# A change to a kernel

A Trainium2 kernel in Tile for eight cores. Each change is traced through the code before it is run; then its result is given, and at the end why.

## The inputs

From the reference program:

~~~python
kernel_name = 'mk_adj_preln_d4_adj_r2_5a9217'
~~~

The reference program's inputs, by name, type and shape, before any split over the cores:

~~~text
x: bfloat16 [2048, 128]
adj: bfloat16 [2048, 2048]
L0_gnn_weight: bfloat16 [128, 128]
L0_gnn_att_weight: bfloat16 [4, 64]
L2_gnn_W: bfloat16 [3, 128, 128]
L3_gnn_W: bfloat16 [128, 128]
L3_gnn_a: bfloat16 [1, 256]
~~~

## The kernel

This version passes the check below.

~~~python
from concourse import mybir
import concourse.bass as bass
from concourse.masks import make_identity
BF = mybir.dt.bfloat16
F32 = mybir.dt.float32
OP = mybir.AluOpType
ACTF = mybir.ActivationFunctionType
AX = mybir.AxisListType
GROUPS = [list(range(8))]
H = 4
EPS = 1e-5
NW0, NW1, NW2A, NW2, NW3, NW4A, NW4, NW5A, NW5 = 6, 3, 3, 6, 9, 3, 6, 3, 8
DHELP = (1, 3, 5, 7)
def input_shard_spec():
    return {"x": (("core_a", "core_b", "hbm"), None)}
def kernel(tc, ins, outs):
    nc = tc.nc
    x, adj = ins["x"], ins["adj"]
    out = outs[0]
    nc.scalar.preload_act_table_set("natural_log_exp_and_others")
    PE, DVE, ACT = mybir.EngineType.PE, mybir.EngineType.DVE, mybir.EngineType.Activation
    with tc.sbuf_pool(name="sb", bufs=1) as sb, tc.sbuf_pool(name="wk", bufs=2) as wk, \
            tc.psum_pool(name="ps", bufs=1) as ps, tc.manual_schedule(engines={PE, DVE, ACT}):
        def psbig():
            return ps.tile([128, 2, 512], F32, name="pbig", tag="big", bufs=2)
        def psmm(shape, dt=F32):
            return ps.tile(shape, dt, name="pmm", tag="mm", bufs=2)
        def behind(ld, trig):
            tc.add_manual_dep(ld.ins, trig.ins.name, mybir.DependencyInfo(mybir.DependencyClass.Sync, mybir.DependencyReason.DATA),
                              reason="load behind the send")
        xb = sb.tile([128, 2, 128], BF, name="xb")
        nc.sync.dma_start(out=xb[:], in_=x[:, :].rearrange("(p t) f -> p t f", t=2))
        wext = sb.tile([128, 136], BF, name="wext")
        nc.scalar.dma_start(out=wext[:, 0:128], in_=ins["L0_gnn_weight"][:, :])
        attb = sb.tile([128, 4, 2, 32], BF, name="attb")
        nc.scalar.dma_start(out=attb[:].rearrange("p h s o -> p (h s o)"),
                            in_=ins["L0_gnn_att_weight"][:, :].rearrange("(u h) o -> u (h o)", u=1).to_broadcast([128, 256]))
        pid = nc.sync.partition_id()
        arow = sb.tile([128, 2, 2048], BF, name="arow")
        arv = adj[bass.ds(pid * 256, 256), :].rearrange("(p t) j -> p t j", t=2)
        for q in range(4):
            nc.sync.dma_start(out=arow[:, :, q * 512:(q + 1) * 512], in_=arv[:, :, q * 512:(q + 1) * 512])
        epst = sb.tile([128, 2], F32, name="epst")
        nc.vector.memset(epst[:, 0:1], EPS)
        nc.vector.memset(epst[:, 1:2], 1e-30)
        ones = sb.tile([128, 128], BF, name="ones")
        nc.vector.memset(ones[:], 1.0)
        ident = sb.tile([128, 128], BF, name="ident")
        make_identity(nc, ident[:])
        identf = sb.tile([128, 128], F32, name="identf")
        make_identity(nc, identf[:])
        def ln_a(src, t, st, mv):
            nc.vector.bn_stats(out=st[:, t], in_=src[:, t])
            nc.vector.bn_aggr(out=mv[:, t], in_=st[:, t])
        def ln_tiles(src, dst, ts):
            st = wk.tile([128, 2, 6], F32, name="st")
            mv = wk.tile([128, 2, 2], F32, name="mv")
            ls = wk.tile([128, 2], F32, name="ls")
            rs = wk.tile([128, 2], F32, name="rs")
            xc = wk.tile([128, 2, 128], F32, name="xc")
            lo, hi = ts[0], ts[-1] + 1
            for t in ts:
                nc.vector.bn_stats(out=st[:, t], in_=src[:, t])
            for t in ts:
                nc.vector.bn_aggr(out=mv[:, t], in_=st[:, t])
            nc.scalar.activation(ls[:, lo:hi], mv[:, lo:hi, 1], ACTF.Ln, bias=epst[:, 0:1])
            nc.scalar.activation(rs[:, lo:hi], ls[:, lo:hi], ACTF.Exp, scale=-0.5)
            for t in ts:
                nc.vector.tensor_scalar(out=xc[:, t], in0=src[:, t], scalar1=mv[:, t, 0:1], scalar2=0.0,
                                        op0=OP.subtract, op1=OP.max)
            for t in ts:
                nc.vector.tensor_scalar_mul(dst[:, t], xc[:, t], rs[:, t:t + 1])
        def allgather(every, mine):
            m = mine if len(mine.shape) == 2 else mine.rearrange("p a b -> p (a b)")
            with tc.collective(replica_groups=GROUPS, shared_outs=[every], sems=1) as cc:
                (recv,) = cc.sems
                inc = cc.remote_dma_broadcast_einops(every, m, remote_sem=recv, repeat="R p f -> S p R f")
                cc.wait_inc(recv, inc, acquire=[every])
                return cc.last_trigger
        def transpose2(src, dst):
            pt = psmm([128, 2, 128], BF)
            for t in range(2):
                nc.tensor.transpose(pt[:, t], src[:, t], ident[:])
            nc.vector.tensor_copy(dst[:], pt[:])
        def warm(n):
            pw_ = psbig()
            for _ in range(n):
                nc.tensor.matmul(pw_[:, 0], ident[:], at[:, 0].rearrange("p a b -> p (a b)"), start=True, stop=True,
                                 skip_group_check=True)
        h0 = sb.tile([128, 2, 128], BF, name="h0")
        ln_tiles(xb, h0, (0, 1))
        wa = sb.tile([128, 2, 4], F32, name="wa")
        tmp = wk.tile([128, 2, 4, 32], F32, name="watmp", bufs=1)
        nc.vector.tensor_tensor(out=tmp[:], in0=wext[:, 0:128].rearrange("p (h o) -> p h o", h=4).unsqueeze(1).to_broadcast([128, 2, 4, 32]),
                                in1=attb[:].rearrange("p h s o -> p s h o"), op=OP.mult)
        nc.vector.tensor_reduce(out=wa[:], in_=tmp[:], axis=AX.X, op=OP.add)
        nc.vector.tensor_copy(wext[:, 128:136], wa[:].rearrange("p s h -> p (s h)"))
        warep = sb.tile([128, 4, 128], BF, name="warep")
        nc.gpsimd.tensor_copy(warep[:], wa[:, 0].unsqueeze(2).to_broadcast([128, 4, 128]))
        paya = sb.tile([128, 10], F32, name="paya")
        h0T = sb.tile([128, 2, 128], BF, name="h0T")
        pt0 = psmm([128, 2, 128], BF)
        for t in range(2):
            nc.tensor.transpose(pt0[:, t], h0[:, t], ident[:])
        nc.scalar.activation(h0T[:], pt0[:], ACTF.Copy, accum_out=paya[:, 9:10])
        pwh = psmm([128, 2, 136])
        for t in range(2):
            nc.tensor.matmul(pwh[:, t], h0T[:, t], wext[:], start=(t == 0), stop=(t == 1), skip_group_check=True)
        nc.vector.tensor_copy(paya[:, 0:8].rearrange("p (t h) -> p t h", t=2), pwh[:, :, 132:136])
        nc.vector.tensor_reduce(out=paya[:, 8:9], in_=pwh[:, :, 128:136], axis=AX.XY, op=OP.max, apply_absolute_value=True)
        eva = sb.tile([128, 8, 10], F32, name="eva")
        allgather(eva[:], paya[:])
        pc = sb.tile([128, 2, 8], F32, name="pc")
        nc.vector.tensor_copy(pc[:], pwh[:, :, 128:136])
        payb = sb.tile([128, 396], BF, name="payb")
        payD = payb[:, 0:264].rearrange("p (t h o) -> p t h o", t=2, h=4)
        payC = payb[:, 264:396].rearrange("p (h o) -> p h o", h=4)
        ec = sb.tile([128, 3, 4], F32, name="ec")
        nc.scalar.activation(ec[:, 0:2], pc[:, :, 4:8], ACTF.Exp, scale=0.2)
        nc.scalar.activation(ec[:, 2], pc[:, 1, 4:8], ACTF.Exp)
        nc.scalar.copy(payD[:, :, :, 32], ec[:, 0:2])
        nc.scalar.copy(payC[:, :, 32], ec[:, 2])
        whv = pwh[:, :, 0:128].rearrange("p t (h o) -> p t h o", h=4)
        nc.vector.tensor_tensor(out=payD[:, :, :, 0:32], in0=whv, in1=ec[:, 0:2].unsqueeze(3).to_broadcast([128, 2, 4, 32]), op=OP.mult)
        nc.vector.tensor_tensor(out=payC[:, :, 0:32], in0=whv[:, 1], in1=ec[:, 2].unsqueeze(2).to_broadcast([128, 4, 32]), op=OP.mult)
        evb = sb.tile([128, 8, 396], BF, name="evb")
        trigb = allgather(evb[:], payb[:])
        rrow = sb.tile([128, 4, 256], BF, name="rrow")
        for hp in range(2):
            prr = psmm([128, 2, 256])
            for hh in range(2):
                nc.tensor.matmul(prr[:, hh], warep[:, hp * 2 + hh], h0T[:].rearrange("p t f -> p (t f)"),
                                 start=(hh == 0), stop=(hh == 1), skip_group_check=True)
            nc.scalar.activation(rrow[:, hp * 2:hp * 2 + 2], prr[:], ACTF.Exp, scale=0.8)
        at = sb.tile([128, 8, 2, 256], BF, name="at")
        mt = sb.tile([128, 8, 2, 256], BF, name="mt")
        mrow = sb.tile([128, 2, 2048], BF, name="mrow")
        diag = sb.tile([128, 2, 4, 128], BF, name="diag")
        for r in range(8):
            pt = psmm([128, 2, 256], BF)
            for tj in range(2):
                for t in range(2):
                    nc.tensor.transpose(pt[:, tj, t * 128:(t + 1) * 128],
                                        arow[:, t, r * 256 + tj:(r + 1) * 256:2], ident[:])
            if r % 2:
                nc.scalar.copy(at[:, r], pt[:])
            else:
                nc.vector.tensor_copy(at[:, r], pt[:])
            if r % 2 == 0:
                q = r // 2
                nc.vector.tensor_scalar(out=mrow[:, :, q * 512:(q + 1) * 512], in0=arow[:, :, q * 512:(q + 1) * 512],
                                        scalar1=0.0, scalar2=None, op0=OP.is_gt)
            if r in (2, 4):
                t = r // 2 - 1
                nc.vector.tensor_tensor(out=diag[:, t], in0=rrow[:, :, t * 128:(t + 1) * 128],
                                        in1=ident[:].unsqueeze(1).to_broadcast([128, 4, 128]), op=OP.mult)
            if r % 2:
                nc.vector.tensor_scalar(out=mt[:, r - 1:r + 1], in0=at[:, r - 1:r + 1], scalar1=0.0, scalar2=None, op0=OP.is_gt)
        gg = sb.tile([128, 8, 4], F32, name="gg")
        gn = sb.tile([128, 8, 4], F32, name="gn")
        nc.scalar.activation(gg[:], eva[:, :, 0:4], ACTF.Exp, scale=0.8)
        nc.scalar.activation(gn[:], eva[:, :, 4:8], ACTF.Exp, scale=-0.8)
        nc.vector.tensor_scalar(out=gn[:], in0=gn[:], scalar1=-1.0, scalar2=None, op0=OP.mult)
        pat = [ps.tile([128, 4, 96], F32, name=f"pat{t}", tag=f"acc{t}") for t in range(2)]
        pbs, ems, eas = {}, {}, {}
        def dg(R):
            pbs[R] = psbig()
            for t in range(2):
                nc.tensor.matmul(pbs[R][:, t], mrow[:, t, R * 256 + 1:(R + 1) * 256:2], diag[:, t].rearrange("p h i -> p (h i)"),
                                 start=True, stop=True, skip_group_check=True)
        def relu(R):
            ea = wk.tile([128, 4, 2, 128], BF, name="ea", bufs=3)
            eas[R] = ea
            for h in range(4):
                src = pbs[R][:, :, h * 128:(h + 1) * 128]
                if h == 3 and R in DHELP:
                    nc.vector.tensor_scalar(out=ea[:, h], in0=src, scalar1=gn[:, R, h:h + 1], scalar2=0.0, op0=OP.add, op1=OP.max)
                else:
                    nc.scalar.activation(ea[:, h], src, ACTF.Relu, bias=gn[:, R, h:h + 1])
        def vmask(R):
            ev = wk.tile([128, 4, 256], BF, name="ev", bufs=3)
            for h in range(4):
                nc.vector.tensor_scalar(out=ev[:, h], in0=rrow[:, h], scalar1=gg[:, R, h:h + 1], scalar2=1.0,
                                        op0=OP.mult, op1=OP.max)
            em = wk.tile([128, 4, 256], BF, name="em", bufs=3)
            ems[R] = em
            eng = nc.gpsimd if R % 2 == 0 else nc.vector
            eng.tensor_tensor(out=em[:], in0=ev[:], in1=mt[:, R, 0].unsqueeze(1).to_broadcast([128, 4, 256]), op=OP.mult)
        first = [True, True]
        def attD(R, last=False):
            for t in range(2):
                sl = slice(t * 128, (t + 1) * 128)
                for h in range(4):
                    nc.tensor.matmul(pat[t][:, h], ems[R][:, h, sl], evb[:, R, h * 33:h * 33 + 96],
                                     start=first[t] and h == 0, stop=last and h == 3, skip_group_check=True)
                first[t] = False
        def mpay(R):
            for t in range(2):
                sl = slice(t * 128, (t + 1) * 128)
                nc.tensor.matmul(pat[t][:, :, 0:33], mt[:, R, 1, sl], evb[:, R, 132:264].rearrange("p (h o) -> p h o", h=4),
                                 start=False, stop=False, skip_group_check=True)
        def attC(R):
            for t in range(2):
                for h in range(4):
                    o = 264 + h * 33 if h < 2 else 300
                    w = 264 + h * 33 - o
                    nc.tensor.matmul(pat[t][:, h] if w == 0 else pat[t][:, h, 0:33], eas[R][:, h, t],
                                     evb[:, R, o:o + 96] if w == 0 else evb[:, R, 264 + h * 33:264 + (h + 1) * 33],
                                     start=False, stop=False, skip_group_check=True)
        dg(0)
        dg(1)
        flg = sb.tile([128, 1], F32, name="flg")
        nc.vector.tensor_reduce(out=flg[:], in_=eva[:, :, 8], axis=AX.X, op=OP.max)
        vmask(0)
        vmask(1)
        for R in range(8):
            relu(R)
            if R + 2 < 8:
                vmask(R + 2)
            if R % 2 == 0:
                attD(R + 1)
                mpay(R)
                attC(R)
                if R + 2 < 8:
                    dg(R + 2)
            else:
                mpay(R)
                attC(R)
                if R + 2 < 8:
                    dg(R + 2)
                attD(R - 1, last=(R == 7))
        hs = sb.tile([128, 1], F32, name="hs")
        nc.vector.tensor_reduce(out=hs[:], in_=eva[:, :, 9], axis=AX.X, op=OP.add)
        hsr = sb.tile([128, 128], BF, name="hsr")
        nc.vector.tensor_scalar(out=hsr[:], in0=hs[:].to_broadcast([128, 128]), scalar1=1.0 / 2048.0, scalar2=None, op0=OP.mult)
        pmean = psmm([128, 128])
        nc.tensor.matmul(pmean[:], hsr[:], wext[:, 0:128], start=True, stop=True)
        warm(NW0)
        acol = sb.tile([128, 8, 2, 256], BF, name="acol")
        acv = adj[:, bass.ds(pid * 256, 256)].rearrange("(r p t) i -> p r t i", r=8, t=2)
        for r in range(8):
            behind(nc.sync.dma_start(out=acol[:, r], in_=acv[:, r]), trigb)
        w2 = sb.tile([128, 3, 128], BF, name="w2")
        behind(nc.sync.dma_start(out=w2[:], in_=ins["L2_gnn_W"][:, :, :].rearrange("k o c -> o k c")), trigb)
        w3 = sb.tile([128, 128], BF, name="w3")
        behind(nc.sync.dma_start(out=w3[:], in_=ins["L3_gnn_W"][:, :]), trigb)
        a3 = sb.tile([128, 2, 128], BF, name="a3")
        behind(nc.sync.dma_start(out=a3[:].rearrange("p s o -> p (s o)"), in_=ins["L3_gnn_a"][:, :].to_broadcast([128, 256])), trigb)
        x1 = sb.tile([128, 2, 128], F32, name="x1")
        h1 = sb.tile([128, 2, 128], BF, name="h1")
        emp = sb.tile([128, 2, 4], F32, name="emp")
        den = sb.tile([128, 2, 4], F32, name="den")
        att = sb.tile([128, 2, 4, 32], F32, name="att")
        me = sb.tile([128, 2, 128], F32, name="me")
        for t in range(2):
            nc.vector.tensor_scalar(out=emp[:, t], in0=pat[t][:, :, 32], scalar1=0.0, scalar2=None, op0=OP.is_equal)
            nc.vector.tensor_tensor(out=den[:, t], in0=pat[t][:, :, 32], in1=emp[:, t], op=OP.add)
        for t in range(2):
            nc.scalar.mul(me[:, t], pmean[:], emp[:, t, 0:1])
        nc.vector.reciprocal(den[:], den[:])
        for t in range(2):
            nc.vector.tensor_tensor(out=att[:, t], in0=pat[t][:, :, 0:32], in1=den[:, t].unsqueeze(2).to_broadcast([128, 4, 32]), op=OP.mult)
        nc.vector.tensor_add(x1[:], xb[:], att[:].rearrange("p t h o -> p t (h o)"))
        nc.vector.tensor_add(x1[:], x1[:], me[:])
        ln_tiles(x1, h1, (0, 1))
        ev1 = sb.tile([128, 8, 256], BF, name="ev1")
        allgather(ev1[:], h1[:])
        pdeg = psmm([128, 2, 96])
        for t in range(2):
            for c in range(16):
                nc.tensor.matmul(pdeg[:, t], acol[:, c // 2, c % 2, t::2], ones[:, 0:96],
                                 start=(t == 0 and c == 0), stop=(c == 15), skip_group_check=True)
        idg = sb.tile([128, 2], F32, name="idg")
        dz = sb.tile([128, 2], F32, name="dz")
        nc.vector.tensor_scalar(out=dz[:], in0=pdeg[:, :, 0], scalar1=0.0, scalar2=None, op0=OP.is_equal)
        nc.vector.tensor_add(idg[:], pdeg[:, :, 0], dz[:])
        nc.vector.reciprocal(idg[:], idg[:])
        nc.vector.tensor_scalar(out=dz[:], in0=dz[:], scalar1=-1.0, scalar2=1.0, op0=OP.mult, op1=OP.add)
        nc.vector.tensor_mul(idg[:], idg[:], dz[:])
        w2T = sb.tile([128, 3, 128], BF, name="w2T")
        pw = psmm([128, 3, 128], BF)
        for k in range(3):
            nc.tensor.transpose(pw[:, k], w2[:, k], ident[:])
        w2f = sb.tile([128, 3, 128], F32, name="w2f")
        nc.vector.tensor_copy(w2f[:], pw[:])
        nc.vector.tensor_sub(w2T[:, 0], w2f[:, 0], w2f[:, 2])
        nc.vector.tensor_copy(w2T[:, 1], w2f[:, 1])
        nc.vector.tensor_scalar_mul(w2T[:, 2], w2f[:, 2], 2.0)
        warm(NW1)
        x2 = sb.tile([128, 2, 128], F32, name="x2")
        h2 = sb.tile([128, 2, 128], BF, name="h2")
        for t in range(2):
            p1 = psmm([128, 128])
            for c in range(16):
                nc.tensor.matmul(p1[:], acol[:, c // 2, c % 2, t::2], ev1[:, c // 2, (c % 2) * 128:(c % 2 + 1) * 128],
                                 start=(c == 0), stop=(c == 15))
            nc.vector.scalar_tensor_tensor(out=x2[:, t], in0=p1[:], scalar=idg[:, t:t + 1], in1=x1[:, t],
                                           op0=OP.mult, op1=OP.add)
            ln_tiles(x2, h2, (t,))
        ev2 = sb.tile([128, 8, 256], BF, name="ev2")
        allgather(ev2[:], h2[:])
        h2T = sb.tile([128, 2, 128], BF, name="h2T")
        warm(NW2A)
        transpose2(h2, h2T)
        warm(NW2)
        w3a = sb.tile([128, 2], F32, name="w3a")
        tmp3 = wk.tile([128, 2, 128], F32, name="tmp3", bufs=1)
        nc.vector.tensor_tensor(out=tmp3[:], in0=w3[:].unsqueeze(1).to_broadcast([128, 2, 128]), in1=a3[:], op=OP.mult)
        nc.vector.tensor_reduce(out=w3a[:], in_=tmp3[:], axis=AX.X, op=OP.add)
        w3e = sb.tile([128, 130], BF, name="w3e")
        nc.vector.tensor_copy(w3e[:, 0:128], w3[:])
        nc.vector.tensor_copy(w3e[:, 128:130], w3a[:])
        w3r = sb.tile([128, 2, 128], BF, name="w3r")
        nc.vector.tensor_copy(w3r[:], w3a[:].unsqueeze(2).to_broadcast([128, 2, 128]))
        pT = psmm([128, 256])
        for c in range(16):
            nc.tensor.matmul(pT[:], ev2[:, c // 2, (c % 2) * 128:(c % 2 + 1) * 128], at[:, c // 2, c % 2],
                             start=(c == 0), stop=(c == 15))
        t1T = sb.tile([128, 2, 128], BF, name="t1T")
        nc.vector.tensor_copy(t1T[:, 0], pT[:, 0:128])
        nc.scalar.copy(t1T[:, 1], pT[:, 128:256])
        pV = psmm([128, 2, 128])
        for t in range(2):
            nc.tensor.matmul(pV[:, t], t1T[:, t], w2T[:, 2], start=(t == 0), stop=(t == 1), skip_group_check=True)
        v = sb.tile([128, 2, 128], BF, name="v")
        nc.vector.tensor_copy(v[:, 0], pV[:, 0])
        nc.scalar.copy(v[:, 1], pV[:, 1])
        ev3 = sb.tile([128, 8, 256], BF, name="ev3")
        allgather(ev3[:], v[:])
        x3 = sb.tile([128, 2, 128], F32, name="x3")
        h3 = sb.tile([128, 2, 128], BF, name="h3")
        p2 = [psmm([128, 128]) for t in range(2)]
        for t in range(2):
            nc.tensor.matmul(p2[t][:], h2T[:, t], w2T[:, 0], start=True, stop=False)
            nc.tensor.matmul(p2[t][:], t1T[:, t], w2T[:, 1], start=False, stop=False)
        warm(NW3)
        for t in range(2):
            for c in range(16):
                nc.tensor.matmul(p2[t][:], at[:, c // 2, c % 2, t * 128:(t + 1) * 128],
                                 ev3[:, c // 2, (c % 2) * 128:(c % 2 + 1) * 128], start=False, stop=(c == 15))
            nc.vector.tensor_add(x3[:, t], p2[t][:], x2[:, t])
            ln_tiles(x3, h3, (t,))
        warm(NW4A)
        h3T = sb.tile([128, 2, 128], BF, name="h3T")
        transpose2(h3, h3T)
        pay4 = sb.tile([128, 134], F32, name="pay4")
        h3Tf = h3T[:].rearrange("p t f -> p (t f)")
        prc = ps.tile([128, 2, 256], F32, name="prc", tag="acc0")
        for s in range(2):
            nc.tensor.matmul(prc[:, s], w3r[:, s], h3Tf, start=(s == 0), stop=(s == 1), skip_group_check=True)
        pxw = psmm([128, 2, 130])
        for t in range(2):
            nc.tensor.matmul(pxw[:, t], h3T[:, t], w3e[:], start=(t == 0), stop=(t == 1), skip_group_check=True)
        nc.scalar.activation(pay4[:, 0:128].bitcast(BF), prc[:, 0], ACTF.Exp, scale=0.99)
        sc4 = pay4[:, 128:134].rearrange("p (s t) -> p s t", s=3)
        nc.scalar.activation(sc4[:, 0], pxw[:, :, 129], ACTF.Exp)
        nc.scalar.activation(sc4[:, 1], pxw[:, :, 129], ACTF.Exp, scale=0.01)
        nc.scalar.activation(sc4[:, 2], pxw[:, :, 128], ACTF.Exp, scale=0.99)
        ev4 = sb.tile([128, 8, 134], F32, name="ev4")
        allgather(ev4[:], pay4[:])
        xw = sb.tile([128, 2, 128], BF, name="xw")
        nc.vector.tensor_copy(xw[:], pxw[:, :, 0:128])
        evx = sb.tile([128, 8, 256], BF, name="evx")
        allgather(evx[:], xw[:])
        qr3 = sb.tile([128, 256], BF, name="qr3")
        nc.scalar.activation(qr3[:], prc[:, 1], ACTF.Exp, scale=0.99)
        warm(NW4)
        def sc(R, k, t):
            return ev4[:, R, 128 + k * 2 + t:129 + k * 2 + t]
        DTAGS = {0: "arow", 1: "mrow", 2: "mt", 3: "acol", 4: "evb"}
        den3 = []
        g1 = [psbig() for _ in range(2)]
        brow = ev4[:].bitcast(BF)[:, :, 0:256]
        for c in range(16):
            if c % 2 == 0:
                dpair = sb.tile([128, 2, 8, 256], BF, name=f"den3_{c}", tag=DTAGS.get(c // 2, f"den3_{c}"))
            d = dpair[:, c % 2]
            den3.append(d)
            nc.vector.tensor_scalar(out=d, in0=brow, scalar1=sc(c // 2, 0, c % 2), scalar2=sc(c // 2, 1, c % 2),
                                    op0=OP.mult, op1=OP.max)
            for j in range(8):
                nc.tensor.matmul(g1[j // 4][:, (j % 4) // 2, (j % 2) * 256:(j % 2 + 1) * 256],
                                 d[:, j // 2, (j % 2) * 128:(j % 2 + 1) * 128], at[:, c // 2, c % 2],
                                 start=(c == 0 and j % 2 == 0), stop=(c == 15), skip_group_check=True)
        pY = ps.tile([128, 2, 128], F32, name="pY", tag="acc1")
        a3ts = {}
        def finish(R, pn, js):
            lo, n = js[0] * 256, len(js) * 256
            sl = slice(lo, lo + n)
            if R not in a3ts:
                a3ts[R] = wk.tile([128, 512], BF, name="a3t")
            sq = wk.tile([128, 512], F32, name="sq")
            nc.scalar.activation(sq[:, sl], pn, ACTF.Square)
            nc.scalar.activation(sq[:, sl], sq[:, sl], ACTF.Ln, bias=epst[:, 1:2])
            rc = wk.tile([128, 512], BF, name="rc")
            nc.scalar.activation(rc[:, sl], sq[:, sl], ACTF.Exp, scale=-1.0)
            dT = wk.tile([128, 2, 256], BF, name="dT")
            for tj in js:
                nc.vector.tensor_scalar(out=dT[:, tj], in0=qr3[:], scalar1=sc(R, 2, tj), scalar2=1.0, op0=OP.mult, op1=OP.max)
            dn = wk.tile([128, 512], BF, name="dn")
            nc.vector.tensor_tensor(out=dn[:, sl], in0=pn, in1=dT[:].rearrange("p a b -> p (a b)")[:, sl], op=OP.mult)
            nc.vector.tensor_tensor(out=a3ts[R][:, sl], in0=dn[:, sl], in1=rc[:, sl], op=OP.mult)
        def ymm(R, js):
            for tj in js:
                for t in range(2):
                    nc.tensor.matmul(pY[:, t], a3ts[R][:, tj * 256 + t * 128:tj * 256 + (t + 1) * 128],
                                     evx[:, R, tj * 128:(tj + 1) * 128],
                                     start=(R == 0 and tj == 0 and t == 0), stop=(R == 7 and tj == 1), skip_group_check=True)
        pns = {}
        for R in range(4, 8):
            pn = psmm([128, 2, 256])
            pns[R] = pn
            for tj in range(2):
                for c in range(16):
                    nc.tensor.matmul(pn[:, tj], den3[c][:, R, tj * 128:(tj + 1) * 128], at[:, c // 2, c % 2],
                                     start=(c == 0 and tj == 0), stop=(c == 15), skip_group_check=True)
                if R == 4 and tj == 0:
                    finish(0, g1[0][:, 0], (0, 1))
                if R == 4 and tj == 1:
                    finish(1, g1[0][:, 1], (0, 1))
                    ymm(0, (0, 1))
                if R == 5 and tj == 0:
                    finish(2, g1[1][:, 0], (0, 1))
                    ymm(1, (0, 1))
                if R == 5 and tj == 1:
                    finish(3, g1[1][:, 1], (0, 1))
                    ymm(2, (0, 1))
                if R == 6 and tj == 0:
                    finish(4, pns[4][:].rearrange("p a b -> p (a b)"), (0, 1))
                    ymm(3, (0, 1))
                if R == 6 and tj == 1:
                    finish(5, pns[5][:].rearrange("p a b -> p (a b)"), (0, 1))
                    ymm(4, (0, 1))
                if R == 7 and tj == 0:
                    finish(6, pns[6][:].rearrange("p a b -> p (a b)"), (0, 1))
                    finish(7, pn[:, 0], (0,))
                    ymm(5, (0, 1))
        ymm(6, (0, 1))
        finish(7, pn[:, 1], (1,))
        ymm(7, (0,))
        warm(NW5A)
        ymm(7, (1,))
        y = sb.tile([128, 2, 128], BF, name="y")
        nc.vector.tensor_scalar_mul(y[:, 0], pY[:, 0], sc4[:, 1, 0:1])
        nc.scalar.mul(y[:, 1], pY[:, 1], sc4[:, 1, 1:2])
        ev5 = sb.tile([128, 8, 256], BF, name="ev5")
        allgather(ev5[:], y[:])
        warm(NW5)
        xo = sb.tile([128, 2, 128], BF, name="xo")
        for t in range(2):
            p3 = psmm([128, 128])
            for c in range(16):
                nc.tensor.matmul(p3[:], at[:, c // 2, c % 2, t * 128:(t + 1) * 128],
                                 ev5[:, c // 2, (c % 2) * 128:(c % 2 + 1) * 128], start=(c == 0), stop=(c == 15))
            nc.vector.tensor_add(xo[:, t], p3[:], x3[:, t])
        ev6 = sb.tile([128, 8, 256], BF, name="ev6")
        allgather(ev6[:], xo[:])
        ov = out[:, :].rearrange("(r p t) f -> p r (t f)", r=8, t=2)
        nc.sync.dma_start(out=ov[:, 0:4], in_=ev6[:, 0:4])
        nc.scalar.dma_start(out=ov[:, 4:8], in_=ev6[:, 4:8])
~~~

## The check

Each version is built for the chip and then run in the instruction-level simulator with its race detector on. The run must end, and the outputs must be finite and agree with the reference within bounds. A version can fail by a data race, a semaphore race, a deadlock, NaN or inf, wrong values, a read of memory that it has not written, or a refusal by the build. The simulator fills memory that was never written with NaN and refuses most reads of bytes that still belong to an earlier tile. Tile gives a tile its slot at its first write; tiles of one tag take their slots in the order in which the code first writes them, while other ready work may be reordered; a deadlock over slots is found when the kernel is built.

## Change 1, to the kernel above

~~~diff
--- before.py
+++ after.py
@@ -11,13 +11,14 @@
 EPS = 1e-5
 NW0, NW1, NW2A, NW2, NW3, NW4A, NW4, NW5A, NW5 = 6, 3, 3, 6, 9, 3, 6, 3, 8
 DHELP = (1, 3, 5, 7)
+POOLR = (0, 2, 4, 6)
+LIM = 40.0
 def input_shard_spec():
     return {"x": (("core_a", "core_b", "hbm"), None)}
 def kernel(tc, ins, outs):
     nc = tc.nc
     x, adj = ins["x"], ins["adj"]
     out = outs[0]
-    nc.scalar.preload_act_table_set("natural_log_exp_and_others")
     PE, DVE, ACT = mybir.EngineType.PE, mybir.EngineType.DVE, mybir.EngineType.Activation
     with tc.sbuf_pool(name="sb", bufs=1) as sb, tc.sbuf_pool(name="wk", bufs=2) as wk, \
             tc.psum_pool(name="ps", bufs=1) as ps, tc.manual_schedule(engines={PE, DVE, ACT}):
@@ -35,16 +36,21 @@
         attb = sb.tile([128, 4, 2, 32], BF, name="attb")
         nc.scalar.dma_start(out=attb[:].rearrange("p h s o -> p (h s o)"),
                             in_=ins["L0_gnn_att_weight"][:, :].rearrange("(u h) o -> u (h o)", u=1).to_broadcast([128, 256]))
+        nc.scalar.preload_act_table_set("natural_log_exp_and_others")
         pid = nc.sync.partition_id()
         arow = sb.tile([128, 2, 2048], BF, name="arow")
         arv = adj[bass.ds(pid * 256, 256), :].rearrange("(p t) j -> p t j", t=2)
-        for q in range(4):
-            nc.sync.dma_start(out=arow[:, :, q * 512:(q + 1) * 512], in_=arv[:, :, q * 512:(q + 1) * 512])
+        for q in range(2):
+            for t in range(2):
+                nc.sync.dma_start(out=arow[:, t, q * 1024:(q + 1) * 1024], in_=arv[:, t, q * 1024:(q + 1) * 1024])
         epst = sb.tile([128, 2], F32, name="epst")
         nc.vector.memset(epst[:, 0:1], EPS)
         nc.vector.memset(epst[:, 1:2], 1e-30)
         ones = sb.tile([128, 128], BF, name="ones")
         nc.vector.memset(ones[:], 1.0)
+        evbf = sb.tile([128, 8 * 396 + 64], BF, name="evb")
+        nc.vector.memset(evbf[:, 8 * 396:], 0.0)
+        evb = evbf[:, 0:8 * 396].rearrange("p (r f) -> p r f", r=8)
         ident = sb.tile([128, 128], BF, name="ident")
         make_identity(nc, ident[:])
         identf = sb.tile([128, 128], F32, name="identf")
@@ -85,19 +91,39 @@
         def warm(n):
             pw_ = psbig()
             for _ in range(n):
-                nc.tensor.matmul(pw_[:, 0], ident[:], at[:, 0].rearrange("p a b -> p (a b)"), start=True, stop=True,
+                nc.tensor.matmul(pw_[:, 0], ident[:], mrow[:, 0, 0:512], start=True, stop=True,
                                  skip_group_check=True)
+        def after(a, b):
+            tc.add_manual_dep(a.ins, b.ins.name, mybir.DependencyInfo(mybir.DependencyClass.NoSync, mybir.DependencyReason.SCHED_ONLY),
+                              reason="queue order")
         h0 = sb.tile([128, 2, 128], BF, name="h0")
-        ln_tiles(xb, h0, (0, 1))
         wa = sb.tile([128, 2, 4], F32, name="wa")
         tmp = wk.tile([128, 2, 4, 32], F32, name="watmp", bufs=1)
-        nc.vector.tensor_tensor(out=tmp[:], in0=wext[:, 0:128].rearrange("p (h o) -> p h o", h=4).unsqueeze(1).to_broadcast([128, 2, 4, 32]),
+        nc.gpsimd.tensor_tensor(out=tmp[:], in0=wext[:, 0:128].rearrange("p (h o) -> p h o", h=4).unsqueeze(1).to_broadcast([128, 2, 4, 32]),
                                 in1=attb[:].rearrange("p h s o -> p s h o"), op=OP.mult)
+        st = wk.tile([128, 2, 6], F32, name="st")
+        mv = wk.tile([128, 2, 2], F32, name="mv")
+        ls = wk.tile([128, 2], F32, name="ls")
+        rs = wk.tile([128, 2], F32, name="rs")
+        xc = wk.tile([128, 2, 128], F32, name="xc")
+        for t in range(2):
+            nc.vector.bn_stats(out=st[:, t], in_=xb[:, t])
+        for t in range(2):
+            nc.vector.bn_aggr(out=mv[:, t], in_=st[:, t])
+        nc.scalar.activation(ls[:], mv[:, :, 1], ACTF.Ln, bias=epst[:, 0:1])
+        nc.scalar.activation(rs[:], ls[:], ACTF.Exp, scale=-0.5)
+        for t in range(2):
+            nc.vector.tensor_scalar(out=xc[:, t], in0=xb[:, t], scalar1=mv[:, t, 0:1], scalar2=0.0, op0=OP.subtract, op1=OP.max)
         nc.vector.tensor_reduce(out=wa[:], in_=tmp[:], axis=AX.X, op=OP.add)
+        for t in range(2):
+            nc.vector.tensor_scalar_mul(h0[:, t], xc[:, t], rs[:, t:t + 1])
         nc.vector.tensor_copy(wext[:, 128:136], wa[:].rearrange("p s h -> p (s h)"))
-        warep = sb.tile([128, 4, 128], BF, name="warep")
-        nc.gpsimd.tensor_copy(warep[:], wa[:, 0].unsqueeze(2).to_broadcast([128, 4, 128]))
-        paya = sb.tile([128, 10], F32, name="paya")
+        mrow = sb.tile([128, 2, 2048], BF, name="mrow")
+        mdeg = sb.tile([128, 2, 2], F32, name="mdeg")
+        def mask_rows(q, t):
+            nc.vector.tensor_scalar(out=mrow[:, t, q * 1024:(q + 1) * 1024], in0=arow[:, t, q * 1024:(q + 1) * 1024],
+                                    scalar1=0.0, scalar2=0.0, op0=OP.is_gt, op1=OP.add, accum_out=mdeg[:, t, q:q + 1])
+        paya = sb.tile([128, 18], F32, name="paya")
         h0T = sb.tile([128, 2, 128], BF, name="h0T")
         pt0 = psmm([128, 2, 128], BF)
         for t in range(2):
@@ -106,63 +132,64 @@
         pwh = psmm([128, 2, 136])
         for t in range(2):
             nc.tensor.matmul(pwh[:, t], h0T[:, t], wext[:], start=(t == 0), stop=(t == 1), skip_group_check=True)
+        mask_rows(0, 0)
+        pcl = sb.tile([128, 2, 8], F32, name="pcl")
+        nc.vector.tensor_scalar(out=pcl[:], in0=pwh[:, :, 128:136], scalar1=LIM, scalar2=-LIM, op0=OP.min, op1=OP.max)
+        nc.vector.tensor_copy(paya[:, 10:18].rearrange("p (t h) -> p t h", t=2), pcl[:, :, 4:8])
         nc.vector.tensor_copy(paya[:, 0:8].rearrange("p (t h) -> p t h", t=2), pwh[:, :, 132:136])
         nc.vector.tensor_reduce(out=paya[:, 8:9], in_=pwh[:, :, 128:136], axis=AX.XY, op=OP.max, apply_absolute_value=True)
-        eva = sb.tile([128, 8, 10], F32, name="eva")
+        eva = sb.tile([128, 8, 18], F32, name="eva")
         allgather(eva[:], paya[:])
-        pc = sb.tile([128, 2, 8], F32, name="pc")
-        nc.vector.tensor_copy(pc[:], pwh[:, :, 128:136])
         payb = sb.tile([128, 396], BF, name="payb")
         payD = payb[:, 0:264].rearrange("p (t h o) -> p t h o", t=2, h=4)
         payC = payb[:, 264:396].rearrange("p (h o) -> p h o", h=4)
         ec = sb.tile([128, 3, 4], F32, name="ec")
-        nc.scalar.activation(ec[:, 0:2], pc[:, :, 4:8], ACTF.Exp, scale=0.2)
-        nc.scalar.activation(ec[:, 2], pc[:, 1, 4:8], ACTF.Exp)
+        rf = sb.tile([128, 2, 4], F32, name="rf")
+        nc.scalar.activation(ec[:, 0:2], pcl[:, :, 4:8], ACTF.Exp, scale=0.2)
+        nc.scalar.activation(ec[:, 2], pcl[:, 1, 4:8], ACTF.Exp)
+        nc.scalar.activation(rf[:], pcl[:, :, 0:4], ACTF.Exp, scale=0.8)
         nc.scalar.copy(payD[:, :, :, 32], ec[:, 0:2])
         nc.scalar.copy(payC[:, :, 32], ec[:, 2])
         whv = pwh[:, :, 0:128].rearrange("p t (h o) -> p t h o", h=4)
+        praw = sb.tile([128, 2, 4], F32, name="praw")
+        nc.vector.tensor_copy(praw[:], pwh[:, :, 128:132])
         nc.vector.tensor_tensor(out=payD[:, :, :, 0:32], in0=whv, in1=ec[:, 0:2].unsqueeze(3).to_broadcast([128, 2, 4, 32]), op=OP.mult)
         nc.vector.tensor_tensor(out=payC[:, :, 0:32], in0=whv[:, 1], in1=ec[:, 2].unsqueeze(2).to_broadcast([128, 4, 32]), op=OP.mult)
-        evb = sb.tile([128, 8, 396], BF, name="evb")
-        trigb = allgather(evb[:], payb[:])
+        trigb = allgather(evb, payb[:])
+        payw = sb.tile([128, 2, 128], BF, name="payw")
+        nc.scalar.copy(payw[:], pwh[:, :, 0:128])
+        diag = sb.tile([128, 2, 4, 128], BF, name="diag")
         rrow = sb.tile([128, 4, 256], BF, name="rrow")
-        for hp in range(2):
-            prr = psmm([128, 2, 256])
-            for hh in range(2):
-                nc.tensor.matmul(prr[:, hh], warep[:, hp * 2 + hh], h0T[:].rearrange("p t f -> p (t f)"),
-                                 start=(hh == 0), stop=(hh == 1), skip_group_check=True)
-            nc.scalar.activation(rrow[:, hp * 2:hp * 2 + 2], prr[:], ACTF.Exp, scale=0.8)
-        at = sb.tile([128, 8, 2, 256], BF, name="at")
+        for t in range(2):
+            for h in range(4):
+                if t == 0:
+                    nc.vector.tensor_scalar_mul(diag[:, t, h], ident[:], rf[:, t, h:h + 1])
+                else:
+                    nc.scalar.mul(diag[:, t, h], ident[:], rf[:, t, h:h + 1])
+        mask_rows(0, 1)
+        for t in range(2):
+            prr = ps.tile([128, 4, 128], F32, name="prr", tag=f"acc{t}")
+            nc.tensor.matmul(prr[:].rearrange("p h i -> p (h i)"), ones[:], diag[:, t].rearrange("p h i -> p (h i)"), start=True, stop=True)
+            nc.scalar.copy(rrow[:, :, t * 128:(t + 1) * 128], prr[:])
         mt = sb.tile([128, 8, 2, 256], BF, name="mt")
-        mrow = sb.tile([128, 2, 2048], BF, name="mrow")
-        diag = sb.tile([128, 2, 4, 128], BF, name="diag")
-        for r in range(8):
-            pt = psmm([128, 2, 256], BF)
-            for tj in range(2):
-                for t in range(2):
-                    nc.tensor.transpose(pt[:, tj, t * 128:(t + 1) * 128],
-                                        arow[:, t, r * 256 + tj:(r + 1) * 256:2], ident[:])
-            if r % 2:
-                nc.scalar.copy(at[:, r], pt[:])
+        def mask_cols(q, act):
+            pt = psmm([128, 2, 2, 256], BF)
+            for rr in range(2):
+                for tj in range(2):
+                    for t in range(2):
+                        nc.tensor.transpose(pt[:, rr, tj, t * 128:(t + 1) * 128],
+                                            mrow[:, t, (2 * q + rr) * 256 + tj:(2 * q + rr + 1) * 256:2], ident[:])
+            if act:
+                nc.scalar.copy(mt[:, 2 * q:2 * q + 2], pt[:])
             else:
-                nc.vector.tensor_copy(at[:, r], pt[:])
-            if r % 2 == 0:
-                q = r // 2
-                nc.vector.tensor_scalar(out=mrow[:, :, q * 512:(q + 1) * 512], in0=arow[:, :, q * 512:(q + 1) * 512],
-                                        scalar1=0.0, scalar2=None, op0=OP.is_gt)
-            if r in (2, 4):
-                t = r // 2 - 1
-                nc.vector.tensor_tensor(out=diag[:, t], in0=rrow[:, :, t * 128:(t + 1) * 128],
-                                        in1=ident[:].unsqueeze(1).to_broadcast([128, 4, 128]), op=OP.mult)
-            if r % 2:
-                nc.vector.tensor_scalar(out=mt[:, r - 1:r + 1], in0=at[:, r - 1:r + 1], scalar1=0.0, scalar2=None, op0=OP.is_gt)
+                nc.vector.tensor_copy(mt[:, 2 * q:2 * q + 2], pt[:])
         gg = sb.tile([128, 8, 4], F32, name="gg")
         gn = sb.tile([128, 8, 4], F32, name="gn")
-        nc.scalar.activation(gg[:], eva[:, :, 0:4], ACTF.Exp, scale=0.8)
-        nc.scalar.activation(gn[:], eva[:, :, 4:8], ACTF.Exp, scale=-0.8)
+        nc.scalar.activation(gg[:], eva[:, :, 10:14], ACTF.Exp, scale=0.8)
+        nc.scalar.activation(gn[:], eva[:, :, 14:18], ACTF.Exp, scale=-0.8)
         nc.vector.tensor_scalar(out=gn[:], in0=gn[:], scalar1=-1.0, scalar2=None, op0=OP.mult)
         pat = [ps.tile([128, 4, 96], F32, name=f"pat{t}", tag=f"acc{t}") for t in range(2)]
-        pbs, ems, eas = {}, {}, {}
+        pbs, ems, eas, emi = {}, {}, {}, {}
         def dg(R):
             pbs[R] = psbig()
             for t in range(2):
@@ -184,58 +211,89 @@
                                         op0=OP.mult, op1=OP.max)
             em = wk.tile([128, 4, 256], BF, name="em", bufs=3)
             ems[R] = em
-            eng = nc.gpsimd if R % 2 == 0 else nc.vector
-            eng.tensor_tensor(out=em[:], in0=ev[:], in1=mt[:, R, 0].unsqueeze(1).to_broadcast([128, 4, 256]), op=OP.mult)
+            eng = nc.gpsimd if R in POOLR else nc.vector
+            emi[R] = eng.tensor_tensor(out=em[:], in0=ev[:], in1=mt[:, R, 0].unsqueeze(1).to_broadcast([128, 4, 256]), op=OP.mult)
+            if R in POOLR:
+                after(emi[R], trigb)
         first = [True, True]
-        def attD(R, last=False):
+        def attD(R, t, last=False):
+            sl = slice(t * 128, (t + 1) * 128)
+            for h in range(4):
+                nc.tensor.matmul(pat[t][:, h], ems[R][:, h, sl], evb[:, R, h * 33:h * 33 + 96],
+                                 start=first[t] and h == 0, stop=last and h == 3, skip_group_check=True)
+            first[t] = False
+        def mpay(R, t):
+            sl = slice(t * 128, (t + 1) * 128)
+            nc.tensor.matmul(pat[t][:, :, 0:33], mt[:, R, 1, sl], evb[:, R, 132:264].rearrange("p (h o) -> p h o", h=4),
+                             start=False, stop=False, skip_group_check=True)
+        def attC(R, t, last=False):
+            for h in range(4):
+                o = R * 396 + 264 + h * 33
+                nc.tensor.matmul(pat[t][:, h], eas[R][:, h, t], evbf[:, o:o + 96],
+                                 start=False, stop=last and h == 3, skip_group_check=True)
+        def ordD(R):
             for t in range(2):
-                sl = slice(t * 128, (t + 1) * 128)
-                for h in range(4):
-                    nc.tensor.matmul(pat[t][:, h], ems[R][:, h, sl], evb[:, R, h * 33:h * 33 + 96],
-                                     start=first[t] and h == 0, stop=last and h == 3, skip_group_check=True)
-                first[t] = False
-        def mpay(R):
+                attD(R, t)
+        def ordC(R):
             for t in range(2):
-                sl = slice(t * 128, (t + 1) * 128)
-                nc.tensor.matmul(pat[t][:, :, 0:33], mt[:, R, 1, sl], evb[:, R, 132:264].rearrange("p (h o) -> p h o", h=4),
-                                 start=False, stop=False, skip_group_check=True)
-        def attC(R):
-            for t in range(2):
-                for h in range(4):
-                    o = 264 + h * 33 if h < 2 else 300
-                    w = 264 + h * 33 - o
-                    nc.tensor.matmul(pat[t][:, h] if w == 0 else pat[t][:, h, 0:33], eas[R][:, h, t],
-                                     evb[:, R, o:o + 96] if w == 0 else evb[:, R, 264 + h * 33:264 + (h + 1) * 33],
-                                     start=False, stop=False, skip_group_check=True)
+                mpay(R, t)
+                attC(R, t)
+        mask_cols(0, False)
         dg(0)
         dg(1)
+        vmask(0)
+        mask_rows(1, 0)
+        vmask(1)
+        mask_rows(1, 1)
+        mask_cols(1, False)
+        vmask(2)
+        emp = sb.tile([128, 2], F32, name="emp")
+        hs = sb.tile([128, 1], F32, name="hs")
+        hsr = sb.tile([128, 128], BF, name="hsr")
+        meanb = sb.tile([128, 4, 33], BF, name="meanb")
+        dge = sb.tile([128, 2, 128], BF, name="dge")
         flg = sb.tile([128, 1], F32, name="flg")
-        nc.vector.tensor_reduce(out=flg[:], in_=eva[:, :, 8], axis=AX.X, op=OP.max)
-        vmask(0)
-        vmask(1)
+        evw = sb.tile([128, 8, 256], BF, name="evw")
+        DPOS = {0: (), 1: (1,), 2: (0,), 3: (3,), 4: (2,), 5: (5,), 6: (4,), 7: (7, 6)}
         for R in range(8):
             relu(R)
+            if R + 3 < 8 and R != 0:
+                vmask(R + 2)
+            elif R in (5, ):
+                vmask(R + 2)
+            if R in (0, 2):
+                mask_cols(2 + R // 2, False)
+            for r in DPOS[R]:
+                if R < 7:
+                    ordD(r)
+            if R < 7:
+                ordC(R)
             if R + 2 < 8:
-                vmask(R + 2)
-            if R % 2 == 0:
-                attD(R + 1)
-                mpay(R)
-                attC(R)
-                if R + 2 < 8:
-                    dg(R + 2)
-            else:
-                mpay(R)
-                attC(R)
-                if R + 2 < 8:
-                    dg(R + 2)
-                attD(R - 1, last=(R == 7))
-        hs = sb.tile([128, 1], F32, name="hs")
-        nc.vector.tensor_reduce(out=hs[:], in_=eva[:, :, 9], axis=AX.X, op=OP.add)
-        hsr = sb.tile([128, 128], BF, name="hsr")
-        nc.vector.tensor_scalar(out=hsr[:], in0=hs[:].to_broadcast([128, 128]), scalar1=1.0 / 2048.0, scalar2=None, op0=OP.mult)
-        pmean = psmm([128, 128])
-        nc.tensor.matmul(pmean[:], hsr[:], wext[:, 0:128], start=True, stop=True)
+                dg(R + 2)
+            if R == 2:
+                nc.vector.tensor_tensor(out=emp[:], in0=mdeg[:, :, 0], in1=mdeg[:, :, 1], op=OP.add)
+                nc.vector.tensor_scalar(out=emp[:], in0=emp[:], scalar1=0.0, scalar2=None, op0=OP.is_equal)
+                nc.vector.tensor_reduce(out=hs[:], in_=eva[:, :, 9], axis=AX.X, op=OP.add)
+                nc.vector.tensor_scalar(out=hsr[:], in0=hs[:].to_broadcast([128, 128]), scalar1=1.0 / 2048.0, scalar2=None, op0=OP.mult)
+                for t in range(2):
+                    nc.vector.tensor_scalar_mul(dge[:, t], ident[:], emp[:, t:t + 1])
+                nc.vector.memset(meanb[:, :, 32], 1.0)
+                nc.vector.tensor_reduce(out=flg[:], in_=eva[:, :, 8], axis=AX.X, op=OP.max)
+                pmean = psmm([128, 128])
+                nc.tensor.matmul(pmean[:], hsr[:], wext[:, 0:128], start=True, stop=True)
+                nc.vector.tensor_copy(meanb[:, :, 0:32], pmean[:].rearrange("p (h o) -> p h o", h=4))
+            if R == 4:
+                for t in range(2):
+                    nc.tensor.matmul(pat[t][:, :, 0:33], dge[:, t], meanb[:], start=False, stop=False, skip_group_check=True)
+        for t in range(2):
+            for r in DPOS[7]:
+                attD(r, t)
+            mpay(7, t)
+            attC(7, t, True)
         warm(NW0)
+        trigw = allgather(evw[:], payw[:])
+        after(trigw, emi[2])
+        after(emi[4], trigw)
         acol = sb.tile([128, 8, 2, 256], BF, name="acol")
         acv = adj[:, bass.ds(pid * 256, 256)].rearrange("(r p t) i -> p r t i", r=8, t=2)
         for r in range(8):
@@ -248,23 +306,30 @@
         behind(nc.sync.dma_start(out=a3[:].rearrange("p s o -> p (s o)"), in_=ins["L3_gnn_a"][:, :].to_broadcast([128, 256])), trigb)
         x1 = sb.tile([128, 2, 128], F32, name="x1")
         h1 = sb.tile([128, 2, 128], BF, name="h1")
-        emp = sb.tile([128, 2, 4], F32, name="emp")
         den = sb.tile([128, 2, 4], F32, name="den")
         att = sb.tile([128, 2, 4, 32], F32, name="att")
-        me = sb.tile([128, 2, 128], F32, name="me")
-        for t in range(2):
-            nc.vector.tensor_scalar(out=emp[:, t], in0=pat[t][:, :, 32], scalar1=0.0, scalar2=None, op0=OP.is_equal)
-            nc.vector.tensor_tensor(out=den[:, t], in0=pat[t][:, :, 32], in1=emp[:, t], op=OP.add)
-        for t in range(2):
-            nc.scalar.mul(me[:, t], pmean[:], emp[:, t, 0:1])
-        nc.vector.reciprocal(den[:], den[:])
-        for t in range(2):
+        for t in range(2):
+            nc.vector.reciprocal(den[:, t], pat[t][:, :, 32])
             nc.vector.tensor_tensor(out=att[:, t], in0=pat[t][:, :, 0:32], in1=den[:, t].unsqueeze(2).to_broadcast([128, 4, 32]), op=OP.mult)
-        nc.vector.tensor_add(x1[:], xb[:], att[:].rearrange("p t h o -> p t (h o)"))
-        nc.vector.tensor_add(x1[:], x1[:], me[:])
-        ln_tiles(x1, h1, (0, 1))
+        for t in range(2):
+            nc.vector.tensor_add(x1[:, t], xb[:, t], att[:, t].rearrange("p h o -> p (h o)"))
+            ln_tiles(x1, h1, (t,))
+        at = sb.tile([128, 8, 2, 256], BF, name="at")
+        def adj_cols(q, act):
+            pt = psmm([128, 2, 2, 256], BF)
+            for rr in range(2):
+                for tj in range(2):
+                    for t in range(2):
+                        nc.tensor.transpose(pt[:, rr, tj, t * 128:(t + 1) * 128],
+                                            arow[:, t, (2 * q + rr) * 256 + tj:(2 * q + rr + 1) * 256:2], ident[:])
+            if act:
+                nc.scalar.copy(at[:, 2 * q:2 * q + 2], pt[:])
+            else:
+                nc.vector.tensor_copy(at[:, 2 * q:2 * q + 2], pt[:])
         ev1 = sb.tile([128, 8, 256], BF, name="ev1")
         allgather(ev1[:], h1[:])
+        adj_cols(0, True)
+        adj_cols(1, False)
         pdeg = psmm([128, 2, 96])
         for t in range(2):
             for c in range(16):
@@ -300,8 +365,9 @@
         ev2 = sb.tile([128, 8, 256], BF, name="ev2")
         allgather(ev2[:], h2[:])
         h2T = sb.tile([128, 2, 128], BF, name="h2T")
-        warm(NW2A)
         transpose2(h2, h2T)
+        adj_cols(2, True)
+        adj_cols(3, False)
         warm(NW2)
         w3a = sb.tile([128, 2], F32, name="w3a")
         tmp3 = wk.tile([128, 2, 128], F32, name="tmp3", bufs=1)
~~~

### Trace

1. Diff in order.
- Constants `POOLR`, `LIM`; the table preload moves after two scalar DMAs.
- `arow` loads become four [128, 1024] pieces by (q, t).
- `evb` becomes a view of `evbf` [128, 3232] BF (name "evb"), with a 64-column zero tail.
- `warm` reads `mrow[:, 0, 0:512]` instead of `at[:, 0]`; `after` is added.
- First layernorm is inlined; `tmp` moves to GpSimd; `mask_rows` writes `mrow` and `mdeg`.
- `paya`/`eva` widen to 18; `pcl`, `rf`, `praw`, `payw` appear; `rrow` comes from `prr` in tags acc0/acc1.
- `mask_cols` fills `mt` through tag "mm"; `attD`, `mpay`, `attC` are split by t, and the R loop follows `DPOS`.
- The mean enters `pat` by matmul; `evw` gather is added; `at` is built later by `adj_cols`; `warm(NW2A)` is dropped.

2. `arow` loads: q in 0..1, t in 0..1 cover columns 0..1023 and 1024..2047 of both t. `mask_rows(q, t)` reads exactly one such piece. All 4096 columns are covered.

3. `evbf` reach: in `attC`, `o = R * 396 + 264 + h * 33`. For R=0, h=0 the range is 264..359; for R=3, h=3 it is 1551..1646; for R=7, h=3 it is 3135..3230. The gather writes 0..3167 and `nc.vector.memset(evbf[:, 8 * 396:], 0.0)` writes 3168..3231. No unwritten byte is read. `attD` at R=7, h=3 ends at 2772+99+96=2967, inside the gathered region.

4. Moved names: `warm` is a closure and `mrow` is bound before the first call, `warm(NW0)`. `at` is first written in `adj_cols(0, True)`, after that call, so the change of operand removes one early read. The question is the later calls, since `mrow` shares its tag: `DTAGS = {0: "arow", 1: "mrow", 2: "mt", 3: "acol", 4: "evb"}`.

5. Slots of tag "mrow": pool `sb` has bufs=1, so one slot of 2*2048*2 = 8192 bytes. At c=0 `dpair` takes tag "arow". At c=2, `c // 2` is 1 and a new `dpair` [128, 2, 8, 256] takes tag "mrow". Its first write is `nc.vector.tensor_scalar(out=d, ...)` at c=2. That write needs the old `mrow` released, and a release depends on all accessors of the tile.

6. Accessors of `mrow`: `mask_rows`, `mask_cols`, `dg`, and every `warm`. NW0 through NW4 precede the c loop. After the loop come `warm(NW5A)` (3 matmuls, between `ymm(7, (0,))` and `ymm(7, (1,))`) and `warm(NW5)` (8 matmuls, after the `ev5` gather). Both read `mrow[:, 0, 0:512]`. So release of `mrow` waits for the last of `warm(NW5)`.

7. Can PE reach those matmuls first? PE is under `tc.manual_schedule(engines={PE, DVE, ACT})`, which keeps its written order. At c=2 PE must run `nc.tensor.matmul(g1[...], d[...], at[...])` with d from the `dpair` on tag "mrow", and this stands ahead of `warm(NW5A)`. That matmul waits for DVE's write of d; the write waits for the slot; the slot waits for `warm(NW5)`; that waits on PE behind the matmul. `ymm(7, ...)` also depends on `den3[2]` through `finish`. Before the change `warm` read `at`, whose tag nobody reuses, so the cycle is new. Nothing in the diff alters `DTAGS` or the two late calls. The cycle closes on every schedule and is found over slots at build.

8. Other sharers: `arow` is last read in `adj_cols(3, False)`, before the c loop; `mt` in `mpay(7, t)`; `acol` in the p1 matmuls; `evbf` in `attC(7, t, True)`. All precede the loop, so those four slots come free.

9. `em` ring, 3 slots: em0, em1, em2 are written before the loop. At R=1 `vmask(3)` takes em1's slot, freed by `ordD(1)` at R=1, and at R=2 `vmask(4)` needs em0's slot, freed by `ordD(0)` at R=2. Before it PE runs `ordD(1)`, `ordC(1)` (ea1 precedes `vmask(3)` on DVE), `dg(3)`, then the `mask_cols(3)` transposes, whose "mm" slot was freed by the copy of `mask_cols(1)`. At R=3 `vmask(5)` takes em3's slot, freed by `ordD(3)` at R=3; `ordD(3)` and `ordC(3)` need only earlier DVE work. At R=5 `vmask(7)` takes em5's slot, freed at R=5. This ring turns without a cycle.

10. `pat` accumulation order: `DPOS[0]` is `()`, so at R=0 PE runs `ordC(0)`: `mpay(0, t)` and `attC(0, t)`, all `start=False`. The only start is `start=first[t] and h == 0` in `attD`, first reached by `ordD(1)` at R=1. By the Trainium skill's PSUM page, a `first_mm` matmul clears the written bits of the whole bank on its quadrants, and later matmuls overwrite where the bit is clear. `pat[t]` is one bank (4*96*4 = 1536 bytes). The R=0 sums are therefore overwritten from R=1 on, so rank 0's C and mask-payload terms are lost. Before that, they add onto bits that the `prr` matmul left set in the same acc slot. This is a second fault, visible only if the kernel runs.

11. `pat` tail: for t in 0..1, `attD(7)`, `attD(6)`, `mpay(7)`, `attC(7, t, True)`; `em7` is written at R=5. The mean matmul at R=4 reads `dge` and `meanb`, both written at R=2. `meanb[:, :, 32]` and 0:32 are both written.

12. Small operands: `tmp` on GpSimd has SBUF inputs only, legal. `mask_cols` and `adj_cols` PSUM tiles are 2*2*256*2 = 2048 bytes, one bank. `after(emi[4], trigw)` ties a Pool operation to a later-traced trigger; `payw` depends only on `pwh`, so it does not need `emi[4]`. The engine of `wait_inc` is not printed, and no verdict rests on it.

13. Weighing: the cycle in step 7 is certain and met while the kernel is built. The fault in step 10 would show only in a run. The forecast is that the build stops on a deadlock over the "mrow" slot.

Verdict before the run: it deadlocks (chance of passing: 3 in 100).

### Result

The version deadlocked.

~~~text
concourse.bass_interp.DeadlockException: Deadlock detected!
Tile den3_2_960 (needed by I-961, InstTensorScalarPtr from kernel.py::445) is waiting for a slot of tag 'mrow' of pool 'sb' (bufs=1); all of that tag's slots are held by mrow_157.
If the tiles on a line above must be live at the same time, raise bufs= for their tag or give some of them another tag.
Core 0, ins I-962, InstMatmult from kernel.py::448 deadlocked waiting for instruction I-961, InstTensorScalarPtr from kernel.py::445 to complete in instruction I-962
Core 0, ins I-963, InstMatmult from kernel.py::448 deadlocked waiting for instruction I-961, InstTensorScalarPtr from kernel.py::445 to complete in instruction I-963
Core 0, ins I-963, InstMatmult from kernel.py::448 deadlocked waiting for instruction I-962, InstMatmult from kernel.py::448 to start in instruction I-963
Core 0, ins I-964, InstMatmult from kernel.py::448 deadlocked waiting for instruction I-962, InstMatmult from kernel.py::448 to start in instruction I-964
Core 0, ins I-965, InstMatmult from kernel.py::448 deadlocked waiting for instruction I-963, InstMatmult from /
~~~

## Trying a fix

Steps 6 and 7 found this: `den3_2_960`, needed by I-961, awaits tag 'mrow' (bufs=1), held by `mrow_157`; matmuls from I-962 wait behind it. The message is cut after I-965. Late `warm` calls need `at`. Step 10's lost start is mended in `mpay`, too.

~~~diff
--- before.py
+++ after.py
@@ -89,8 +89,10 @@
                 nc.tensor.transpose(pt[:, t], src[:, t], ident[:])
             nc.vector.tensor_copy(dst[:], pt[:])
-        def warm(n):
+        def warm(n, src=None):
+            if src is None:
+                src = mrow[:, 0, 0:512]
             pw_ = psbig()
             for _ in range(n):
-                nc.tensor.matmul(pw_[:, 0], ident[:], mrow[:, 0, 0:512], start=True, stop=True,
+                nc.tensor.matmul(pw_[:, 0], ident[:], src, start=True, stop=True,
                                  skip_group_check=True)
         def after(a, b):
@@ -226,5 +228,6 @@
             sl = slice(t * 128, (t + 1) * 128)
             nc.tensor.matmul(pat[t][:, :, 0:33], mt[:, R, 1, sl], evb[:, R, 132:264].rearrange("p (h o) -> p h o", h=4),
-                             start=False, stop=False, skip_group_check=True)
+                             start=first[t], stop=False, skip_group_check=True)
+            first[t] = False
         def attC(R, t, last=False):
             for h in range(4):
@@ -505,5 +508,5 @@
         finish(7, pn[:, 1], (1,))
         ymm(7, (0,))
-        warm(NW5A)
+        warm(NW5A, at[:, 0].rearrange("p a b -> p (a b)"))
         ymm(7, (1,))
         y = sb.tile([128, 2, 128], BF, name="y")
@@ -512,5 +515,5 @@
         ev5 = sb.tile([128, 8, 256], BF, name="ev5")
         allgather(ev5[:], y[:])
-        warm(NW5)
+        warm(NW5, at[:, 0].rearrange("p a b -> p (a b)"))
         xo = sb.tile([128, 2, 128], BF, name="xo")
         for t in range(2):
~~~

The last reader of `mrow` becomes `warm(NW4)`, ahead of the c loop, so its slot frees before `den3_2`. `at` is complete by then and its tag is not reused. `mpay(0, t)` now opens each `pat` bank, and `ordD(1)` only adds. No tile is added. The remaining risk is the manual dependence of `emi[4]` on the later-traced `trigw`, or another fault that the deadlock hid; a pass is likelier than not. Chance of passing: 77 in 100.

The patched version passed the check.

The run confirms that the patched version builds and passes; it was not run on a chip. The `warm` lines and the `mpay` lines were not run apart, so the `mpay` lines are not proven necessary by it. The patch cures the cycle and takes back only the operand of the two late `warm` calls. `warm(NW4)` still reads `mrow` just before the c loop, so the write to `den3_2` waits for it; it could take `at` as well. "Late `warm` calls need `at`" is too strong: they need a tile whose slot no later tile has to take there.

## Why change 1 failed

The rule comes from the code and from Tile: a slot comes free only after every access to its tile, and an engine under `tc.manual_schedule` keeps its written order. Where the new tile can only have the old tile's slot, a reader of the old tile that stands behind a consumer of the new one on such an engine therefore closes a cycle. Before the change `warm` read `at`, whose tag nothing reuses.

The second fault has its rule in the Trainium skill's PSUM page: a start clears the written bits of its whole bank on its quadrants, so among groups open at once there only the first matmul issued may carry it.

On a chip. The build stops while the instructions are being ordered, so no program exists and nothing reaches a chip.

The trace in hindsight. Steps 5 to 7 decided it: one slot, the late warms and PE order.

Recounted: 3232 columns in `evbf`, reads ending at 3230, 8192 bytes of `mrow`, 1536 bytes per `pat[t]` and 2048 per transpose tile; all hold. Step 9 finds no cycle in the `em` ring, and that holds.

Step 10's second fault is real in the code, but no run shows it. The patched version does not have it, since `mpay` takes `start=first[t]` and the later `attD` matmuls only add.

Step 12 left the wait's engine open. By default `wait_inc` holds no engine, so it adds nothing to the cycle. The manual dependence of `emi[4]` on the later-traced `trigw` did not stop the patched version.

To carry over. When a helper called throughout a kernel is pointed at another tile, list its last call and check whether a later tile has to take that tile's slot while work that waits for the later tile stands ahead of that call on the same in-order engine.
